# Layer 1: output batch epilogue on the Vector engine split into five parts and spread over the tiles of the next head's body

A Trainium2 kernel in raw Bass, reviewed for correctness before it was run.

## The reference

~~~python
import numpy as np
import jax
import jax.numpy as jnp
def _softmax(x, axis=-1):
    return jax.nn.softmax(x, axis=axis)
def _gelu(x):
    return jax.nn.gelu(x, approximate=True)
def _silu(x):
    return jax.nn.silu(x)
def _sigmoid(x):
    return jax.nn.sigmoid(x)
def _layernorm(x, axis=-1, eps=1e-05):
    m = jnp.mean(x, axis=axis, keepdims=True)
    v = jnp.var(x, axis=axis, keepdims=True)
    return (x - m) / jnp.sqrt(v + eps)
def _scatter_add(tgt, idx, src, axis=0):
    return tgt.at[idx].add(src)
def _segment_sum(src, seg, n):
    return jax.ops.segment_sum(src, seg, n)
kernel_name = 'mk_adj_resnorm_d2_adj_r2_51872e'
def setup_inputs(seed: int=0):
    np.random.seed(seed)
    _w = jnp.asarray
    def _rec_inputs():
        import jax
        import jax.numpy as jnp
        _gk = jax.random.key(seed)
        x = -0.000929 + 1 * jax.random.normal(jax.random.fold_in(_gk, 1), (8, 1024, 64), jnp.float32)
        _a = jax.random.bernoulli(jax.random.fold_in(_gk, 2), 0.00195312, (1024, 1024))
        _a = jnp.logical_or(_a, jnp.swapaxes(_a, -1, -2))
        _a = jnp.logical_or(_a, jnp.eye(1024, dtype=bool))
        _af = _a.astype(jnp.float32)
        adj = _af
        return (x, adj)
    x, adj = _rec_inputs()
    def _L0_gnn_setup():
        import jax, jax.numpy as jnp
        import numpy as np
        NEG = -1000000000.0
        key = jax.random.key(seed)
        ks = jax.random.split(key, 14)
        B, N, E, NF, NH = (8, 1024, 64, 64, 64)
        x = jax.random.normal(ks[0], (B, N, NF), dtype=jnp.float32)
        base = jax.nn.one_hot(jax.random.randint(ks[1], (N,), 0, E), E, dtype=jnp.float32)
        extra = (jax.random.uniform(ks[2], (N, E)) < 0.03).astype(jnp.float32)
        H = jnp.clip(base + extra, 0.0, 1.0)
        adj = (jax.random.uniform(ks[3], (N, N)) < 0.01).astype(jnp.float32)
        adj = jnp.clip(adj + jnp.eye(N, dtype=jnp.float32), 0.0, 1.0)
        s_in = 1.0 / np.sqrt(NF)
        s_h = 1.0 / np.sqrt(NH)
        W = jax.random.normal(ks[4], (NF, NH), dtype=jnp.float32) * s_in
        W_ind = jax.random.normal(ks[5], (NF, NH), dtype=jnp.float32) * s_in
        a_node = jax.random.normal(ks[6], (NH,), dtype=jnp.float32) * s_h
        a_gn = jax.random.normal(ks[7], (NH,), dtype=jnp.float32) * s_h
        a_ge = jax.random.normal(ks[8], (NH,), dtype=jnp.float32) * s_h
        fcW = jax.random.normal(ks[9], (NH, 2 * NH), dtype=jnp.float32) * s_h
        fcb = jnp.zeros((2 * NH,), dtype=jnp.float32)
        av = jax.random.normal(ks[10], (2 * NH,), dtype=jnp.float32) / np.sqrt(2 * NH)
        return {'x': x, 'H': H, 'adj': adj, 'nhid': NH, 'W': W, 'W_ind': W_ind, 'a_node': a_node, 'a_gn': a_gn, 'a_ge': a_ge, 'fcW': fcW, 'fcb': fcb, 'av': av}
    _L0_gnn_all = _L0_gnn_setup()
    _L0_gnn_in = {k: v for k, v in _L0_gnn_all.items() if k in ('H', 'W', 'W_ind', 'a_node', 'a_gn', 'a_ge', 'fcW', 'fcb', 'av')}
    del _L0_gnn_all
    def _L1_gnn_setup():
        import jax, jax.numpy as jnp
        import numpy as np
        NEG_INF = -1e+16
        def gat_layer(x, graph, W, b):
            h = x @ W
            s = jnp.einsum('bnd,bmd->bnm', h, h) * graph
            s = jnp.where(s == 0.0, NEG_INF, s)
            a = jax.nn.softmax(s, axis=2)
            return jnp.einsum('bnm,bmd->bnd', a, h) + b
        key = jax.random.key(seed)
        k1, k2, k3, k4, k5, k6 = jax.random.split(key, 6)
        B, N, C_IN, HID, HEADS, C_OUT = (16, 512, 64, 128, 8, 64)
        flow_x = jax.random.normal(k1, (B, N, C_IN), dtype=jnp.float32)
        graph = jax.random.randint(k2, (N, N), 0, 2).astype(jnp.float32)
        Wh = jax.random.normal(k3, (HEADS, C_IN, HID), dtype=jnp.float32)
        bh = jax.random.normal(k4, (HEADS, HID), dtype=jnp.float32)
        W_out = jax.random.normal(k5, (HID * HEADS, C_OUT), dtype=jnp.float32)
        b_out = jax.random.normal(k6, (C_OUT,), dtype=jnp.float32)
        return {'flow_x': flow_x, 'graph': graph, 'Wh': Wh, 'bh': bh, 'W_out': W_out, 'b_out': b_out}
    _L1_gnn_all = _L1_gnn_setup()
    _L1_gnn_in = {k: v for k, v in _L1_gnn_all.items() if k in ('Wh', 'bh', 'W_out', 'b_out')}
    del _L1_gnn_all
    return {'x': x, 'adj': adj, 'L0_gnn_H': _L0_gnn_in['H'], 'L0_gnn_W': _L0_gnn_in['W'], 'L0_gnn_W_ind': _L0_gnn_in['W_ind'], 'L0_gnn_a_node': _L0_gnn_in['a_node'], 'L0_gnn_a_gn': _L0_gnn_in['a_gn'], 'L0_gnn_a_ge': _L0_gnn_in['a_ge'], 'L0_gnn_fcW': _L0_gnn_in['fcW'], 'L0_gnn_fcb': _L0_gnn_in['fcb'], 'L0_gnn_av': _L0_gnn_in['av'], 'L1_gnn_Wh': _L1_gnn_in['Wh'], 'L1_gnn_bh': _L1_gnn_in['bh'], 'L1_gnn_W_out': _L1_gnn_in['W_out'], 'L1_gnn_b_out': _L1_gnn_in['b_out']}
def reference(x, adj, L0_gnn_H, L0_gnn_W, L0_gnn_W_ind, L0_gnn_a_node, L0_gnn_a_gn, L0_gnn_a_ge, L0_gnn_fcW, L0_gnn_fcb, L0_gnn_av, L1_gnn_Wh, L1_gnn_bh, L1_gnn_W_out, L1_gnn_b_out):
    import jax
    import jax.numpy as jnp
    def _L0_gnn_ref(x, H, adj, nhid, W, W_ind, a_node, a_gn, a_ge, fcW, fcb, av):
        import jax, jax.numpy as jnp
        import numpy as np
        NEG = -1000000000.0
        h = x @ W
        maskEN = H.T
        s = jax.nn.leaky_relu(h @ a_node, 0.2)
        logits = jnp.where(maskEN[None, :, :] > 0, s[:, None, :], NEG)
        alpha = jax.nn.softmax(logits, axis=-1)
        agg = jnp.einsum('ben,bnf->bef', alpha, h)
        beta = jax.nn.sigmoid((h @ a_gn)[:, None, :] + (agg @ a_ge)[:, :, None])
        all_he = beta[..., None] * h[:, None, :, :] + (1.0 - beta[..., None]) * agg[:, :, None, :]
        deg = jnp.maximum(adj.sum(-1), 1.0)[:, None]
        industry = jnp.einsum('nm,bmf->bnf', adj / deg, x @ W_ind)
        all_he = jax.nn.elu(all_he)
        he = jax.nn.elu(agg)
        def attn_scores(f):
            return jnp.tanh(f @ fcW + fcb) @ av
        se = attn_scores(he)
        logits2 = jnp.where(H[None, :, :] > 0, se[:, None, :], NEG)
        coefs1 = jax.nn.softmax(logits2, axis=-1)
        g = jnp.einsum('bne,benf->bnf', coefs1, all_he)
        pair = jnp.stack([industry, g], axis=2)
        coefs2 = jax.nn.softmax(attn_scores(pair), axis=-1)
        out = jnp.einsum('bnk,bnkf->bnf', coefs2, pair)
        return out
    def _L1_gnn_ref(flow_x, graph, Wh, bh, W_out, b_out):
        import jax, jax.numpy as jnp
        import numpy as np
        NEG_INF = -1e+16
        def gat_layer(x, graph, W, b):
            h = x @ W
            s = jnp.einsum('bnd,bmd->bnm', h, h) * graph
            s = jnp.where(s == 0.0, NEG_INF, s)
            a = jax.nn.softmax(s, axis=2)
            return jnp.einsum('bnm,bmd->bnd', a, h) + b
        heads = jax.vmap(lambda W, b: gat_layer(flow_x, graph, W, b))(Wh, bh)
        H, B, N, D = heads.shape
        cat = jnp.moveaxis(heads, 0, 2).reshape(B, N, H * D)
        x = jax.nn.leaky_relu(cat, negative_slope=0.01)
        out = gat_layer(x, graph, W_out, b_out)
        return jax.nn.leaky_relu(out, negative_slope=0.01)
    x = _layernorm(x + _L0_gnn_ref(x, L0_gnn_H, adj, 64, L0_gnn_W, L0_gnn_W_ind, L0_gnn_a_node, L0_gnn_a_gn, L0_gnn_a_ge, L0_gnn_fcW, L0_gnn_fcb, L0_gnn_av), axis=-1)
    x = _layernorm(x + _L1_gnn_ref(x, adj, L1_gnn_Wh, L1_gnn_bh, L1_gnn_W_out, L1_gnn_b_out), axis=-1)
    return x
_drawn_inputs = setup_inputs
def setup_inputs(seed=0):
    import zlib
    import numpy as np
    out = dict(_drawn_inputs(seed))
    spreads = {'L0_gnn_fcb': (0.0, 0.8)}
    factors = {'L0_gnn_a_ge': 3.797, 'L1_gnn_b_out': 7.49}
    for name, (base, spread) in spreads.items():
        noise = np.random.default_rng([zlib.crc32(name.encode()), seed]).standard_normal(out[name].shape)
        drawn = base * np.exp(spread * noise) if base else spread * noise
        out[name] = jnp.asarray(drawn.astype(out[name].dtype))
    for name, factor in factors.items():
        out[name] = (out[name] * factor).astype(out[name].dtype)
    return out
~~~

## The kernel before

This version passed the check below.

Parts that the change does not touch are left out, as marked.

~~~python
from contextlib import ExitStack
import concourse.bass as bass
from concourse import mybir
ALU = mybir.AluOpType
ACT = mybir.ActivationFunctionType
AX = mybir.AxisListType
F32 = mybir.dt.float32
F16 = mybir.dt.float16
BF16 = mybir.dt.bfloat16
P = 128
B, N, F = 8, 1024, 64
E = 64
NT = N // P
HEADS, HID = 8, 128
HALF = 512
K2 = E // 2
OFF_EDGE = 1.0e9
OFF_GRAPH = -float(2 ** 53)
EPS = 1e-5
BIG = 3.0e38
class Net:
    pass
def setup(nc, g, s):
    with ExitStack() as ctx:
        def sb(name, shape, dt=F32):
            return ctx.enter_context(nc.sbuf_tensor(name, shape, dt))
        def sem(name):
            return ctx.enter_context(nc.semaphore(name))
        ps = ctx.enter_context(nc.psum_tensor("ps_setup", [P, 8, HALF], F32))
# ... lines 30 to 53 left out
        WEIGHTS = 15
        with nc.Block() as block:
# ... lines 56 to 90 left out
            def _(dve):
                dve.wait_ge(ident_ready, 1)
                nc.vector.tensor_copy(s.ident16[:, :], s.ident[:, :]).then_inc(stacked, 1)
                nc.vector.tensor_tensor(s.twice[:, :], s.ident[:, 0:F], s.ident[:, F:P], ALU.add).then_inc(stacked, 1)
                dve.wait_ge(stacked, 2)
                nc.vector.tensor_copy(
                    s.pick[:, :, :, :],
                    s.twice[:, :].rearrange("p (j k) -> p k j", j=2).unsqueeze(3).broadcast_to([P, K2, 2, F])).then_inc(stacked, 1)
                dve.wait_ge(loaded_w, 16 * WEIGHTS)
                nc.vector.tensor_copy(s.w_hi[:, :, :], wh[:, :, :]).then_inc(wa_ready, 1)
                dve.wait_ge(wa_ready, 1)
                nc.vector.tensor_tensor(s.w_lo[:, :, :], wh[:, :, :], s.w_hi[:, :, :], ALU.subtract).then_inc(stacked, 1)
                nc.vector.tensor_copy(s.wout_hi[:, :, :], wout[:, :, :]).then_inc(wout_ready, 1)
                dve.wait_ge(wout_ready, 1)
                nc.vector.tensor_tensor(s.wout_lo[:, :, :], wout[:, :, :], s.wout_hi[:, :, :], ALU.subtract).then_inc(stacked, 1)
                nc.vector.tensor_copy(s.anode[:, :], cols[:, 0:1].broadcast_to([F, E])).then_inc(stacked, 1)
                nc.vector.tensor_copy(s.agn[:, :], cols[:, 1:2].broadcast_to([F, P])).then_inc(stacked, 1)
                nc.vector.tensor_copy(s.age[:, :], cols[:, 2:3]).then_inc(stacked, 1)
                nc.vector.tensor_copy(s.av[:, :], avc[:, 0:1].broadcast_to([P, P])).then_inc(stacked, 1)
                nc.vector.tensor_scalar(s.nav[:, :], avc[:, 0:1].broadcast_to([P, F]), -1.0, None, ALU.mult).then_inc(stacked, 1)
                nc.vector.tensor_scalar(s.mask[:, :, :], hrow[:, :, :], 0.0, None, ALU.is_gt).then_inc(mask_ready, 1)
                dve.wait_ge(mask_ready, 1)
                nc.vector.tensor_scalar(s.off[:, :, :], s.mask[:, :, :], 1.0, OFF_EDGE, ALU.subtract, ALU.mult).then_inc(stacked, 1)
                dve.wait_ge(whT_psum, 1)
                nc.vector.tensor_copy(whT[:, :, :, :],
# ... lines 116 to 119 left out
                dve.wait_ge(maskT_ready, 1)
                nc.vector.tensor_scalar(s.offT[:, :], s.maskT[:, :], 1.0, OFF_EDGE, ALU.subtract, ALU.mult).then_inc(stacked, 1)
                dve.wait_ge(gram_psum, 1)
                gp = ps[:, 1:3, :].rearrange("p a n -> p (a n)")
                nc.vector.tensor_copy(s.gram[:, :], gp).then_inc(gram_hi, 1)
                dve.wait_ge(gram_hi, 1)
                nc.vector.tensor_tensor(s.gram[F:P, :], gp[F:P, :], s.gram[F:P, :], ALU.subtract).then_inc(gram_hi, 1)
                for t in range(NT):
                    dve.wait_ge(loaded_adj, 16 * NT)
                    nc.vector.tensor_scalar(s.offgraph[:, t, :], adj[:, t, :], 0.0, OFF_GRAPH, ALU.is_equal, ALU.mult).then_inc(stacked, 1)
                    nc.vector.tensor_reduce(deg[:, t:t + 1], adj[:, t, :], AX.X, ALU.add).then_inc(deg_step, 1)
                dve.wait_ge(deg_step, NT)
                nc.vector.tensor_scalar(deg[:, :], deg[:, :], 1.0, None, ALU.max).then_inc(deg_step, 1)
                dve.wait_ge(deg_step, NT + 1)
                nc.vector.reciprocal(rdeg[:, :], deg[:, :]).then_inc(deg_step, 1)
# ... lines 135 to 142 left out
                for t in range(NT):
                    dve.wait_ge(ind_psum, t + 1)
                    nc.vector.tensor_scalar(s.industry[:, t, :], ps[:, t % 2, :], rdeg[:, t:t + 1], None, ALU.mult).then_inc(ind_ready, 1)
            @block.scalar
            def _(act):
# ... lines 148 to 202 left out
def layer0(nc, s):
    with ExitStack() as ctx:
        def sb(name, shape, dt=F32):
            return ctx.enter_context(nc.sbuf_tensor(name, shape, dt))
        def sem(name):
            return ctx.enter_context(nc.semaphore(name))
        ps = ctx.enter_context(nc.psum_tensor("ps_layer0", [P, 8, HALF], F32))
        def banks(a, rows=P):
            return ps[0:rows, a:a + 2, :].rearrange("p a n -> p (a n)")
        GATES, COEFS, SUMS, MISC = 0, 2, 4, 6
        BUFS = 4
        LAG_W, LAG_SUM = 3, 4
# ... lines 215 to 234 left out
        S = {n: sem("l0_" + n) for n in names}
        misc_full, misc_free = sem("l0_misc_full"), sem("l0_misc_free")
        PREP = "xT h2T s h2 alT agg q fc se p cT cbB".split()
        TAIL = "ind fi fg d oT".split()
        BOTH = "ind xT h2T s h2 fi alT agg q fc se p fg cT d cbB oT".split()
# ... lines 240 to 263 left out
        with nc.Block() as block:
            @block.sync
            def _(sp):
                def fetch_x(n):
                    sp.dma_start(xb[:, :, :], s.X[:, bass.ds(n * NT, NT), :]).then_inc(S["xb_rdy"], 16)
                def slot(ph, k):
                    if ph.prep and k == 0:
# ... lines 271 to 273 left out
                    if ph.run and k == 12:
                        if ph.tail:
                            sp.wait_ge(misc_full, ph.use["ind"] + 1)
                        sp.dma_start(ib[:, :, :], s.industry[:, :, bass.ds(ph.b * F, F)]).then_inc(S["ib_rdy"], 16)
                in_order(sp, slot)
            @block.gpsimd
            def _(pool):
                def slot(ph, k):
                    i = K2 * ph.b + k
                    if ph.run:
                        pool.wait_ge(exp_rdy, i + 1)
                        nc.gpsimd.tensor_tensor(rb[:, k % BUFS, :], rb[:, k % BUFS, :], vb[:, k % BUFS, :], ALU.add).then_inc(added, 1)
                in_order(pool, slot)
            @block.scalar
# ... lines 288 to 347 left out
            def _(dve):
                def slot(ph, k):
                    b, use, i = ph.b, ph.use, K2 * ph.b + k
                    if ph.run:
# ... lines 352 to 354 left out
                        nc.vector.scalar_tensor_tensor(out=vb[:, k % BUFS, :], in0=h2T[:, ph.par, :], scalar=aggc[:, ph.par, k:k + 1],
                                                       in1=banks(GATES), op0=ALU.subtract, op1=ALU.mult).then_inc(gated, 1)
                    late = ph.lagging(k, LAG_W)
                    if late:
# ... lines 359 to 362 left out
                    if ph.prev and k == LAG_SUM - 1:
                        dve.wait_ge(summed, K2 * b)
                        nc.vector.scalar_tensor_tensor(out=gT[:, :], in0=banks(SUMS, F), scalar=-1.0, in1=glin[:, 1 - ph.par, :],
                                                       op0=ALU.add, op1=ALU.add).then_inc(S["gT_rdy"], 1)
                    if ph.tail:
                        finish(ph, k)
                    if ph.prep:
                        prepare(ph, k)
                def finish(ph, k):
                    b, use = ph.b, ph.use
                    if k == 28:
                        dve.wait_ge(misc_free, use["d"] + 1)
                        nc.vector.tensor_tensor(iT[:, :], iT[:, :], gT[:, :], ALU.subtract).then_inc(S["df_rdy"], 1)
                        nc.vector.tensor_scalar(sg[:, :], sg[:, :], 0.5, 0.5, ALU.mult, ALU.add).then_inc(S["sg_rdy"], 1)
                    if k == 29:
                        dve.wait_ge(S["df_rdy"], b)
                        dve.wait_ge(S["sg_rdy"], b)
                        nc.vector.tensor_tensor(sg[:, :], sg[:, :], iT[:, :], ALU.mult).then_inc(S["dfs_rdy"], 1)
                        dve.wait_ge(S["dfs_rdy"], b)
                        nc.vector.tensor_tensor(sg[:, :], sg[:, :], gT[:, :], ALU.add).then_inc(S["o_rdy"], 1)
                    if k == 31:
                        dve.wait_ge(misc_full, use["oT"] + 1)
                        rows = s.X[:, bass.ds((b - 1) * NT, NT), :]
                        nc.vector.tensor_tensor(rows, ps[:, MISC, :].rearrange("p (t f) -> p t f", t=NT), rows, ALU.add).then_inc(misc_free, 1)
                def prepare(ph, k):
                    b, use, nxt = ph.b, ph.use, 1 - ph.par
# ... lines 389 to 392 left out
                    if k == 7:
                        dve.wait_ge(misc_free, use["s"] + 1)
                        nc.vector.scalar_tensor_tensor(out=al[:, :], in0=z[:, :], scalar=0.2, in1=z[:, :], op0=ALU.mult,
                                                       op1=ALU.max).then_inc(S["leaked"], 1)
                        step("leaked")
                        nc.vector.tensor_tensor(z[:, :], al[:, :], s.maskT[:, :], ALU.mult).then_inc(S["masked"], 1)
# ... lines 399 to 403 left out
                    if k == 10:
                        step("al_exp")
                        nc.vector.reciprocal(arec[:, :], asum[:, :]).then_inc(S["arec_rdy"], 1)
                        step("arec_rdy")
                        nc.vector.tensor_scalar(al[:, :], al[:, :], arec[:, 0:1], None, ALU.mult).then_inc(S["al_rdy"], 1)
                    if k == 11:
                        full("alT")
                        nc.vector.tensor_copy(alT[:, :, :].rearrange("p t e -> p (t e)"), ps[:, MISC, :]).then_inc(misc_free, 1)
                    if k == 13:
# ... lines 413 to 415 left out
                        nc.vector.tensor_copy(aggc[F:P, nxt, :], ps[F:P, MISC + 1, K2:E]).then_inc(S["aggc_rdy"], 1)
                        nc.vector.tensor_copy(aggT[:, :, :], ps[0:F, MISC + 1, 0:E].unsqueeze(1).broadcast_to([F, 2, E])).then_inc(misc_free, 1)
                        step("aggc_rdy")
                        nc.vector.tensor_scalar(nagg[:, nxt, :], aggc[:, nxt, :], -1.0, None, ALU.mult)
                    if k == 15:
                        full("q")
                        nc.vector.tensor_scalar(qh[:, :], ps[:, MISC, 0:1], 0.5, None, ALU.mult).then_inc(misc_free, 1)
                        step("e_rdy")
                        nc.vector.tensor_tensor(ur[:, :], aggT[:, 0, :], r64[:, :], ALU.add).then_inc(S["ur_rdy"], 1)
                        step("ur_rdy")
                        nc.vector.scalar_tensor_tensor(out=heT[:, :], in0=e64[:, :], scalar=-1.0, in1=ur[:, :], op0=ALU.add,
                                                       op1=ALU.add).then_inc(S["he_rdy"], 1)
                    if k == 18:
                        full("se")
                        nc.vector.tensor_tensor(l2[:, :, :], ps[:, MISC, 0:E].unsqueeze(1).broadcast_to([P, NT, E]), s.mask[:, :, :],
                                                ALU.mult).then_inc(misc_free, 1)
                        dve.wait_ge(misc_free, use["se"] + 1)
                        nc.vector.tensor_tensor(l2[:, :, :], l2[:, :, :], s.off[:, :, :], ALU.add).then_inc(S["l2b"], 1)
                    if k == 19:
                        step("l2b")
                        nc.vector.tensor_reduce(cmx[:, :], l2[:, :, :], AX.X, ALU.max).then_inc(S["l2m"], 1)
                        step("l2m")
                        nc.vector.tensor_tensor(l2[:, :, :], l2[:, :, :], cmx[:, :].unsqueeze(2).broadcast_to([P, NT, E]),
                                                ALU.subtract).then_inc(S["l2c"], 1)
                    if k == 21:
                        dve.wait_ge(misc_free, use["p"] + 1)
                        nc.vector.tensor_scalar(beta[:, :], beta[:, :], 0.5, 0.5, ALU.mult, ALU.add).then_inc(S["be_rdy"], 1)
                        step("be_rdy")
                        nc.vector.tensor_copy(bst[:, nxt, :], beta[:, :]).then_inc(S["bhi_rdy"], 1)
                    if k == 22:
                        step("l2_exp")
                        nc.vector.tensor_reduce(csum[:, :], l2[:, :, :], AX.X, ALU.add).then_inc(S["l2s"], 1)
                        step("l2s")
                        nc.vector.reciprocal(crec[:, :], csum[:, :]).then_inc(S["l2r"], 1)
# ... lines 450 to 454 left out
                    if k == 24:
                        step("bhi_rdy")
                        nc.vector.tensor_tensor(bst[F:P, nxt, :], beta[F:P, :], bst[F:P, nxt, :], ALU.subtract).then_inc(S["bst_rdy"], 1)
                    if k == 25:
                        dve.wait_ge(misc_free, use["cT"] + 1)
                        nc.vector.tensor_tensor(cb[:, :], cT[0:E, :], beta[0:E, :], ALU.mult).then_inc(S["cb_rdy"], 1)
                        nc.vector.tensor_copy(cst[:, nxt, :], cT[:, :]).then_inc(S["chi_rdy"], 1)
                    if k == 26:
                        step("cb_rdy")
                        nc.vector.tensor_tensor(cob[:, :], cT[0:E, :], cb[:, :], ALU.subtract).then_inc(S["cob_rdy"], 1)
                    if k == 27:
                        step("chi_rdy")
                        nc.vector.tensor_tensor(cst[F:P, nxt, :], cT[F:P, :], cst[F:P, nxt, :], ALU.subtract).then_inc(S["cst_rdy"], 1)
                    if k == 30:
                        full("cbB")
# ... lines 470 to 472 left out
            def _(pe):
                def wide(bank, lhsT, rhs, start=True, stop=True, rows=P):
                    for half in range(2):
                        last = nc.tensor.matmul(ps[0:rows, bank + half, :], lhsT, rhs[:, half * HALF:(half + 1) * HALF],
# ... lines 477 to 480 left out
                def slot(ph, k):
# ... lines 482 to 497 left out
                    if late:
# ... lines 499 to 505 left out
                        pe.wait_ge(weighted, i_late + 1)
                        wide(SUMS, s.twice[:, :], rb[:, j % BUFS, :], start=False, stop=(j == K2 - 1), rows=F).then_inc(summed, 1)
                    if ph.tail:
                        finish(ph, k)
# ... lines 510 to 516 left out
                def transposed(source):
                    for t in range(NT):
                        last = nc.tensor.transpose(ps[0:F, MISC + t // 4, (t % 4) * P:(t % 4 + 1) * P], source[:, t, :], s.ident[:, :])
                    last.then_inc(misc_full, 1)
                def finish(ph, k):
                    b = ph.b
                    if k == 0:
# ... lines 524 to 546 left out
                def prepare(ph, k):
# ... lines 548 to 557 left out
                    if k == 6:
                        freed(ph, "s")
                        wide(MISC, s.anode[:, :], h2T[0:F, nxt, :], rows=E).then_inc(misc_full, 1)
                    if k == 8:
                        freed(ph, "h2")
# ... lines 563 to 600 left out
                    if k == 29:
                        step("cb_rdy")
                        freed(ph, "cbB")
                        wide(MISC, s.ones[0:E, 0:F], cb[:, :], rows=F).then_inc(misc_full, 1)
                in_order(pe, slot)
def norm(nc, s, name):
    with ExitStack() as ctx:
        def sb(n, shape, dt=F32):
            return ctx.enter_context(nc.sbuf_tensor(f"{name}_{n}", shape, dt))
        def sem(n):
            return ctx.enter_context(nc.semaphore(f"{name}_{n}"))
        T = B * NT
        sq, mean, var, root, rec = sb("squares", [P, T, F]), sb("mean", [P, T]), sb("var", [P, T]), sb("root", [P, T]), sb("rec", [P, T])
        summed, meaned, centred, squared, square_sum, shifted, rooted, inverted, normed = (
            sem(n) for n in ("summed", "meaned", "centred", "squared", "square_sum", "shifted", "rooted", "inverted", "normed"))
        def over_f(a):
            return a[:, :].unsqueeze(2).broadcast_to([P, T, F])
        with nc.Block() as block:
            @block.vector
            def _(dve):
                nc.vector.tensor_reduce(mean[:, :], s.X[:, :, :], AX.X, ALU.add).then_inc(summed, 1)
                dve.wait_ge(summed, 1)
                nc.vector.tensor_scalar(mean[:, :], mean[:, :], 1.0 / F, None, ALU.mult).then_inc(meaned, 1)
                dve.wait_ge(meaned, 1)
                nc.vector.tensor_tensor(s.X[:, :, :], s.X[:, :, :], over_f(mean), ALU.subtract).then_inc(centred, 1)
                dve.wait_ge(squared, 1)
                nc.vector.tensor_reduce(var[:, :], sq[:, :, :], AX.X, ALU.add).then_inc(square_sum, 1)
                dve.wait_ge(square_sum, 1)
                nc.vector.tensor_scalar(var[:, :], var[:, :], 1.0 / F, EPS, ALU.mult, ALU.add).then_inc(shifted, 1)
                dve.wait_ge(rooted, 1)
                nc.vector.reciprocal(rec[:, :], root[:, :]).then_inc(inverted, 1)
                dve.wait_ge(inverted, 1)
                nc.vector.tensor_tensor(s.X[:, :, :], s.X[:, :, :], over_f(rec), ALU.mult).then_inc(normed, 1)
            @block.scalar
            def _(act):
                act.wait_ge(centred, 1)
                nc.scalar.activation(sq[:, :, :], s.X[:, :, :], ACT.Square).then_inc(squared, 1)
                act.wait_ge(shifted, 1)
                nc.scalar.activation(root[:, :], var[:, :], ACT.Sqrt).then_inc(rooted, 1)
def layer1(nc, s, out):
    with ExitStack() as ctx:
        def sb(name, shape, dt=F32):
            return ctx.enter_context(nc.sbuf_tensor(name, shape, dt))
        def pb(name, shape, dt=F32):
            return ctx.enter_context(nc.psum_tensor(name, shape, dt))
        def sem(name):
            return ctx.enter_context(nc.semaphore(name))
# ... lines 648 to 685 left out
        USE_END = use_switch(B - 1) + 3
        def reused(i, buffers):
            return not (isinstance(i, int) and i < buffers)
        def in_order(eng, steps):
            def batch(b, after_out, has_next):
                q = first_q(b)
                steps.head_0(b, q, after_out)
# ... lines 693 to 707 left out
        with nc.Block() as block:
# ... lines 709 to 716 left out
            def _(pe):
# ... lines 718 to 790 left out
                def body(q, src, nxt, ready, prev, extra):
                    for t in range(NT):
# ... lines 793 to 800 left out
                        if t > 0:
                            if t == 1 and reused(q, 1):
                                pe.wait_ge(z_ready, q)
                            mix(q, src, t - 1)
                        elif prev is not None:
                            mix(q - 1, prev, NT - 1)
                class Steps:
                    def start(self):
# ... lines 809 to 814 left out
                        for t in range(3):
                            score(0, head[0], t)
                    def head_0(self, b, q, after_out):
                        use = use_base(b)
                        def extra(t):
# ... lines 820 to 894 left out
            def _(act):
# ... lines 896 to 923 left out
                def bias(h, half, use):
                    act.wait_ge(misc_full, use + 1)
                    act.nop(nofuse=True)
                    nc.scalar.activation(cv[:, half, :], misc[:, :], ACT.Identity, bias=s.bh[:, bass.ds(h, 1)]).then_inc(misc_free, 1)
                def queries_out(use):
                    act.wait_ge(misc_free, use)
                    nc.scalar.copy(output.y[0:F, :], output.xh[0:F, :])
                    nc.scalar.copy(output.y[F:P, :], output.xl[F:P, :]).then_inc(y_out, 1)
                def body(q, src, nxt, extra):
                    for t in range(NT):
# ... lines 934 to 941 left out
                def root(first, last):
                    act.wait_ge(n_shift, last)
                    part = var_all[:, first * NT:last * NT]
                    nc.scalar.activation(part, part, ACT.Sqrt).then_inc(n_root, 1)
                class Steps:
                    def start(self):
# ... lines 948 to 951 left out
                        for t in range(2):
                            expo(0, head[0], t)
                            hi(0, t)
                    def head_0(self, b, q, after_out):
                        use = use_base(b)
                        def extra(t):
# ... lines 958 to 1023 left out
            def _(dve):
                def mask(q, t):
                    i = NT * q + t
                    dve.wait_ge(scored, i + 1)
                    if reused(i, 4):
                        dve.wait_ge(exped, i - 3)
                    dve.nop(nofuse=True)
                    nc.vector.tensor_tensor_reduce(tb[:, t % 4, :], ps_s[:, t % 2, :], s.offgraph[:, t, :], -1.0, BIG, ALU.add,
                                                   ALU.min, nm[:, t % 4:t % 4 + 1]).then_inc(masked, 1)
                def keep(q, t):
                    i = NT * q + t
                    dve.wait_ge(turned, i + 1)
                    if reused(i, 2):
                        dve.wait_ge(mixed, i - 1)
                    start = 0 if t % 2 else HALF
                    nc.vector.tensor_copy(pt[:, t % 2, 2 * start:2 * N].bitcast(F32), ps_t[:, start:N]).then_inc(kept_lo, 1)
                def queries_lo(b, h, half, src):
                    dve.wait_ge(y_hi, 16 * b + 2 * h + half + 1)
                    lo = src.y[F:P, half * HALF:(half + 1) * HALF]
                    nc.vector.tensor_tensor(lo, misc[F:P, :], lo, ALU.subtract).then_inc(misc_free, 1)
                def split_x(b):
                    rows, xs = s.X[:, bass.ds(b * NT, NT), :], head[0].xs
                    nc.vector.tensor_copy(xs[:, 0, :, :, :], rows.unsqueeze(2).broadcast_to([P, NT, 2, F])).then_inc(x_hi, 1)
                    dve.wait_ge(x_hi, b + 1)
                    for j in range(2):
                        last = nc.vector.tensor_tensor(xs[:, 1, :, j, :], rows, xs[:, 0, :, j, :], ALU.subtract)
                    last.then_inc(x_split, 1)
                def split_h2(b, use):
                    rows, xs = misc[:, :].rearrange("p (t f) -> p t f", t=NT), output.xs
                    dve.wait_ge(misc_full, use + 1)
                    nc.vector.tensor_copy(xs[:, 0, :, :, :], rows.unsqueeze(2).broadcast_to([P, NT, 2, F])).then_inc(h2_hi, 1)
                    dve.wait_ge(h2_hi, b + 1)
                    for j in range(2):
                        last = nc.vector.tensor_tensor(xs[:, 1, :, j, :], rows, xs[:, 0, :, j, :], ALU.subtract)
                    last.then_inc(misc_free, 1)
                def normalise(q, src):
                    dve.wait_ge(mixed, NT * q + NT)
                    nc.vector.reciprocal(rr[:, :], src.sums).then_inc(z_rec, 1)
                    dve.wait_ge(z_rec, q + 1)
                    nc.vector.tensor_tensor(zf[:, :, :], acc[:, :].rearrange("p (t f) -> p t f", t=NT),
                                            rr[:, :].unsqueeze(2).broadcast_to([P, NT, F]), ALU.mult).then_inc(z_ready, 1)
                def leak(n, h, half, use):
                    dve.wait_ge(misc_free, use + 1)
                    dve.wait_ge(cat_split, 2 * n + half + 1)
                    for to in (catf[:, half, :], cat_part(0, h, half)):
                        last = nc.vector.scalar_tensor_tensor(out=to, in0=cv[:, half, :], scalar=0.01, in1=cv[:, half, :],
                                                              op0=ALU.mult, op1=ALU.max)
                    last.then_inc(cat_ready, 1)
                def finish(b, q):
                    normalise(q, output)
                    dve.wait_ge(z_ready, q + 1)
                    nc.vector.tensor_tensor(ob[:, :, :], zf[:, :, :], s.bout[:, :].unsqueeze(1).broadcast_to([P, NT, F]), ALU.add).then_inc(o_bias, 1)
                    dve.wait_ge(o_bias, b + 1)
                    nc.vector.scalar_tensor_tensor(out=zf[:, :, :], in0=ob[:, :, :], scalar=0.01, in1=ob[:, :, :], op0=ALU.mult,
                                                   op1=ALU.max).then_inc(o_leak, 1)
                    dve.wait_ge(o_leak, b + 1)
                    rows = s.X[:, bass.ds(b * NT, NT), :]
                    nc.vector.tensor_tensor(ob[:, :, :], rows, zf[:, :, :], ALU.add).then_inc(out_added, 1)
                    def over_f(a):
                        return a[:, :].unsqueeze(2).broadcast_to([P, NT, F])
                    dve.wait_ge(out_added, b + 1)
                    nc.vector.tensor_reduce(mean[:, :], ob[:, :, :], AX.X, ALU.add).then_inc(n_sum, 1)
                    dve.wait_ge(n_sum, b + 1)
                    nc.vector.tensor_scalar(mean[:, :], mean[:, :], 1.0 / F, None, ALU.mult).then_inc(n_mean, 1)
                    dve.wait_ge(n_mean, b + 1)
                    nc.vector.tensor_tensor(ob[:, :, :], ob[:, :, :], over_f(mean), ALU.subtract).then_inc(n_centred, 1)
                    dve.wait_ge(n_centred, b + 1)
                    nc.vector.tensor_tensor(zf[:, :, :], ob[:, :, :], ob[:, :, :], ALU.mult).then_inc(n_squared, 1)
                    dve.wait_ge(n_squared, b + 1)
                    nc.vector.tensor_reduce(var[:, :], zf[:, :, :], AX.X, ALU.add).then_inc(n_var, 1)
                    dve.wait_ge(n_var, b + 1)
                    nc.vector.tensor_scalar(var_all[:, bass.ds(b * NT, NT)], var[:, :], 1.0 / F, EPS, ALU.mult, ALU.add).then_inc(n_shift, 1)
                    nc.vector.tensor_scalar(rows, ob[:, :, :], 1.0, None, ALU.mult)
                def invert(first, last):
                    part = var_all[:, first * NT:last * NT]
                    dve.wait_ge(n_root, last - B + 2)
                    nc.vector.reciprocal(part, part).then_inc(n_inverse, 1)
                    dve.wait_ge(n_inverse, last - B + 2)
                def scale(b):
                    rows = s.X[:, b * NT:(b + 1) * NT, :]
                    nc.vector.tensor_tensor(rows, rows, var_all[:, b * NT:(b + 1) * NT].unsqueeze(2).broadcast_to([P, NT, F]),
                                            ALU.mult).then_inc(normed, 1)
                def body(q, src, nxt, extra):
                    for t in range(NT):
                        keep(q, t)
                        if t + 3 < NT:
                            mask(q, t + 3)
                        elif nxt:
                            mask(q + 1, t + 3 - NT)
                        extra(t)
                class Steps:
                    def start(self):
                        split_x(0)
                        queries_lo(0, 0, 0, head[0])
                        queries_lo(0, 0, 1, head[0])
                        for t in range(3):
                            mask(0, t)
                    def head_0(self, b, q, after_out):
                        use = use_base(b)
                        def extra(t):
                            if t == 0 and after_out:
                                finish(b - 2, q - 1)
                            if is_0(b) and t in (1, 2):
                                queries_lo(b, 1, t - 1, head[1])
                            if not is_0(b) and t in (0, 1):
                                queries_lo(b, 1, t, head[1])
                            if not is_0(b) and t == 7:
                                split_h2(b - 1, use + 2)
                        body(q, head[0], True, extra)
                    def head_h(self, b, q, h, par):
                        use = use_head(b, h)
                        def extra(t):
                            if t == 0:
                                normalise(q - 1, head[1 - par])
                            if t in (1, 2):
                                queries_lo(b, h + 1, t - 1, head[1 - par])
                            if t in (5, 6):
                                leak(8 * b + h - 1, h - 1, t - 5, use + t - 2)
                        body(q, head[par], True, extra)
                    def head_7(self, b, q):
                        use = use_head(b, 7)
                        def extra(t):
                            if t == 0:
                                normalise(q - 1, head[0])
                            if t in (5, 6):
                                leak(8 * b + 6, 6, t - 5, use + (0 if is_0(b) else 2) + t - 4)
                        body(q, head[1], not is_0(b), extra)
                    def out(self, b, q, has_next):
                        use = use_switch(b)
                        def extra(t):
                            if t == 0:
                                normalise(q - 1, head[1])
                                if has_next:
                                    split_x(b + 1)
                            if has_next and t in (3, 4):
                                queries_lo(b + 1, 0, t - 3, head[0])
                            if t in (6, 7):
                                leak(8 * b + 7, 7, t - 6, use + (4 if has_next else 0) + t - 5)
                        body(q, output, has_next, extra)
                    def switch(self, b, q):
                        use = use_switch(b)
                        normalise(q - 1, head[1])
                        split_x(b + 1)
                        queries_lo(b + 1, 0, 0, head[0])
                        queries_lo(b + 1, 0, 1, head[0])
                        for t in range(3):
                            mask(q, t)
                        leak(8 * b + 7, 7, 0, use + 5)
                        leak(8 * b + 7, 7, 1, use + 6)
                    def end(self, q):
                        finish(B - 2, q - 1)
                        split_h2(B - 1, USE_END)
                        for t in range(3):
                            mask(q, t)
                        def extra(t):
                            if t == 1:
                                invert(0, B - 1)
                            if t > 0:
                                scale(t - 1)
                        body(q, output, False, extra)
                        finish(B - 1, q)
                        invert(B - 1, B)
                        scale(B - 1)
                in_order(dve, Steps())
            @block.gpsimd
            def _(pool):
                def lo(q, t):
                    i = NT * q + t
                    if reused(i, 4):
                        pool.wait_ge(turned, i - 3)
                    pool.wait_ge(hi_done, i + 1)
                    nc.gpsimd.tensor_tensor(pl[:, t % 4, :], pbuf[:, t % 4, :], ph[:, t % 4, :], ALU.subtract).then_inc(lo_done, 1)
                def split_z(n, q):
                    pool.wait_ge(z_ready, q + 1)
                    pool.nop(nofuse=True)
                    nc.gpsimd.tensor_scalar(zs[:, :, 0, :], zf[:, :, :], 1.0, 0.0, ALU.mult, ALU.add).then_inc(z_hi, 1)
                    pool.wait_ge(z_hi, n + 1)
                    nc.gpsimd.tensor_tensor(zs[:, :, 1, :], zf[:, :, :], zs[:, :, 0, :], ALU.subtract).then_inc(z_split, 1)
                def split_cat(n, h, half):
                    pool.wait_ge(cat_ready, 2 * n + half + 1)
                    nc.gpsimd.tensor_tensor(cat_part(1, h, half), catf[:, half, :], cat_part(0, h, half), ALU.subtract).then_inc(cat_split, 1)
                def body(q, nxt, extra):
                    for t in range(NT):
                        if t + 2 < NT:
                            lo(q, t + 2)
                        elif nxt:
                            lo(q + 1, t + 2 - NT)
                        extra(t)
                class Steps:
                    def start(self):
                        pool.nop(nofuse=True).then_inc(cat_split, 2)
                        lo(0, 0)
                        lo(0, 1)
                    def head_0(self, b, q, after_out):
                        def extra(t):
                            if t == 0 and not is_0(b):
                                split_cat(8 * b - 1, 7, 1)
                        body(q, True, extra)
                    def head_h(self, b, q, h, par):
                        def extra(t):
                            if t == 1:
                                split_z(8 * b + h - 1, q - 1)
                            if t in (6, 7):
                                split_cat(8 * b + h - 1, h - 1, t - 6)
                        body(q, True, extra)
                    def head_7(self, b, q):
# ... lines 1230 to 1253 left out
def build(nc, g, out):
    with ExitStack() as ctx:
        def sb(name, shape, dt=F32):
            return ctx.enter_context(nc.sbuf_tensor(name, shape, dt))
# ... lines 1258 to 1276 left out
_INS = {"x": "x", "adj": "adj", "L0_gnn_H": "H", "L0_gnn_W": "W", "L0_gnn_W_ind": "W_ind", "L0_gnn_a_node": "a_node",
        "L0_gnn_a_gn": "a_gn", "L0_gnn_a_ge": "a_ge", "L0_gnn_fcW": "fcW", "L0_gnn_fcb": "fcb", "L0_gnn_av": "av",
        "L1_gnn_Wh": "Wh", "L1_gnn_bh": "bh", "L1_gnn_W_out": "W_out", "L1_gnn_b_out": "b_out"}
def kernel(**inputs):
# ... lines 1281 to 1286 left out
    for name, short in _INS.items():
        a = _np.ascontiguousarray(inputs[name])
        arrays[f"in_{name}"] = a
        g.__dict__[short] = nc.dram_tensor(f"in_{name}", a.shape, _mybir.dt.from_np(a.dtype), kind="ExternalInput").ap()
    out = nc.dram_tensor("out", (B, N, F), F32, kind="ExternalOutput").ap()
# ... lines 1292 to 1295 left out
~~~

## The change

The epilogue of each output batch (bias, leaky ReLU, residual add, layer-norm statistics) used to run as one long dependent chain of Vector instructions after the first tile of the next batch's head 0. It held up the `keep` and `mask` work that the other engines wait for. The change cuts `finish` into five parts, issued after tiles 0 to 4 of that body, so the chain latency between one part and the next is overlapped with other Vector work. The centred rows now go straight into `s.X` and are squared from there, which removes the closing copy from `ob`.

~~~diff
--- before.py
+++ after.py
@@ -1068,33 +1068,35 @@
                     for to in (catf[:, half, :], cat_part(0, h, half)):
                         last = nc.vector.scalar_tensor_tensor(out=to, in0=cv[:, half, :], scalar=0.01, in1=cv[:, half, :],
                                                               op0=ALU.mult, op1=ALU.max)
                     last.then_inc(cat_ready, 1)
-                def finish(b, q):
-                    normalise(q, output)
-                    dve.wait_ge(z_ready, q + 1)
-                    nc.vector.tensor_tensor(ob[:, :, :], zf[:, :, :], s.bout[:, :].unsqueeze(1).broadcast_to([P, NT, F]), ALU.add).then_inc(o_bias, 1)
-                    dve.wait_ge(o_bias, b + 1)
-                    nc.vector.scalar_tensor_tensor(out=zf[:, :, :], in0=ob[:, :, :], scalar=0.01, in1=ob[:, :, :], op0=ALU.mult,
-                                                   op1=ALU.max).then_inc(o_leak, 1)
-                    dve.wait_ge(o_leak, b + 1)
+                def finish(b, q, part):
                     rows = s.X[:, bass.ds(b * NT, NT), :]
-                    nc.vector.tensor_tensor(ob[:, :, :], rows, zf[:, :, :], ALU.add).then_inc(out_added, 1)
-                    def over_f(a):
-                        return a[:, :].unsqueeze(2).broadcast_to([P, NT, F])
-                    dve.wait_ge(out_added, b + 1)
-                    nc.vector.tensor_reduce(mean[:, :], ob[:, :, :], AX.X, ALU.add).then_inc(n_sum, 1)
-                    dve.wait_ge(n_sum, b + 1)
-                    nc.vector.tensor_scalar(mean[:, :], mean[:, :], 1.0 / F, None, ALU.mult).then_inc(n_mean, 1)
-                    dve.wait_ge(n_mean, b + 1)
-                    nc.vector.tensor_tensor(ob[:, :, :], ob[:, :, :], over_f(mean), ALU.subtract).then_inc(n_centred, 1)
-                    dve.wait_ge(n_centred, b + 1)
-                    nc.vector.tensor_tensor(zf[:, :, :], ob[:, :, :], ob[:, :, :], ALU.mult).then_inc(n_squared, 1)
-                    dve.wait_ge(n_squared, b + 1)
-                    nc.vector.tensor_reduce(var[:, :], zf[:, :, :], AX.X, ALU.add).then_inc(n_var, 1)
-                    dve.wait_ge(n_var, b + 1)
-                    nc.vector.tensor_scalar(var_all[:, bass.ds(b * NT, NT)], var[:, :], 1.0 / F, EPS, ALU.mult, ALU.add).then_inc(n_shift, 1)
-                    nc.vector.tensor_scalar(rows, ob[:, :, :], 1.0, None, ALU.mult)
+                    if part == 0:
+                        normalise(q, output)
+                        dve.wait_ge(z_ready, q + 1)
+                        nc.vector.tensor_tensor(ob[:, :, :], zf[:, :, :], s.bout[:, :].unsqueeze(1).broadcast_to([P, NT, F]), ALU.add).then_inc(o_bias, 1)
+                    if part == 1:
+                        dve.wait_ge(o_bias, b + 1)
+                        nc.vector.scalar_tensor_tensor(out=zf[:, :, :], in0=ob[:, :, :], scalar=0.01, in1=ob[:, :, :], op0=ALU.mult,
+                                                       op1=ALU.max).then_inc(o_leak, 1)
+                        dve.wait_ge(o_leak, b + 1)
+                        nc.vector.tensor_tensor(ob[:, :, :], rows, zf[:, :, :], ALU.add).then_inc(out_added, 1)
+                    if part == 2:
+                        dve.wait_ge(out_added, b + 1)
+                        nc.vector.tensor_reduce(mean[:, :], ob[:, :, :], AX.X, ALU.add).then_inc(n_sum, 1)
+                        dve.wait_ge(n_sum, b + 1)
+                        nc.vector.tensor_scalar(mean[:, :], mean[:, :], 1.0 / F, None, ALU.mult).then_inc(n_mean, 1)
+                    if part == 3:
+                        dve.wait_ge(n_mean, b + 1)
+                        nc.vector.tensor_tensor(rows, ob[:, :, :], mean[:, :].unsqueeze(2).broadcast_to([P, NT, F]), ALU.subtract).then_inc(n_centred, 1)
+                        dve.wait_ge(n_centred, b + 1)
+                        nc.vector.tensor_tensor(zf[:, :, :], rows, rows, ALU.mult).then_inc(n_squared, 1)
+                    if part == 4:
+                        dve.wait_ge(n_squared, b + 1)
+                        nc.vector.tensor_reduce(var[:, :], zf[:, :, :], AX.X, ALU.add).then_inc(n_var, 1)
+                        dve.wait_ge(n_var, b + 1)
+                        nc.vector.tensor_scalar(var_all[:, bass.ds(b * NT, NT)], var[:, :], 1.0 / F, EPS, ALU.mult, ALU.add).then_inc(n_shift, 1)
                 def invert(first, last):
                     part = var_all[:, first * NT:last * NT]
                     dve.wait_ge(n_root, last - B + 2)
                     nc.vector.reciprocal(part, part).then_inc(n_inverse, 1)
@@ -1120,10 +1122,10 @@
                             mask(0, t)
                     def head_0(self, b, q, after_out):
                         use = use_base(b)
                         def extra(t):
-                            if t == 0 and after_out:
-                                finish(b - 2, q - 1)
+                            if after_out and t < 5:
+                                finish(b - 2, q - 1, t)
                             if is_0(b) and t in (1, 2):
                                 queries_lo(b, 1, t - 1, head[1])
                             if not is_0(b) and t in (0, 1):
                                 queries_lo(b, 1, t, head[1])
@@ -1170,9 +1172,10 @@
                             mask(q, t)
                         leak(8 * b + 7, 7, 0, use + 5)
                         leak(8 * b + 7, 7, 1, use + 6)
                     def end(self, q):
-                        finish(B - 2, q - 1)
+                        for part in range(5):
+                            finish(B - 2, q - 1, part)
                         split_h2(B - 1, USE_END)
                         for t in range(3):
                             mask(q, t)
                         def extra(t):
@@ -1180,9 +1183,10 @@
                                 invert(0, B - 1)
                             if t > 0:
                                 scale(t - 1)
                         body(q, output, False, extra)
-                        finish(B - 1, q)
+                        for part in range(5):
+                            finish(B - 1, q, part)
                         invert(B - 1, B)
                         scale(B - 1)
                 in_order(dve, Steps())
             @block.gpsimd
~~~

## The check

The check is the build for the chip, then a run in the instruction-level simulator with its race detector on. The run must end, and the outputs must be finite and agree with the reference within bounds. The ways it can end:

A. it passes
B. a data race: two accesses to the same memory (SBUF, PSUM or DRAM) that nothing orders, a PSUM bank conflict among them
C. a semaphore race: a wait that different increments can meet, or an increment or clear that is not ordered with a wait and can change what the wait sees
D. deadlock or hang: instructions wait on each other for ever, whether the build finds the cycle, the simulator stops, or the run times out
E. NaN or inf turns up in an output or on the way
F. wrong values: finite, but they differ from the reference by more than the check allows
G. a read of memory that was never written or still holds another tile's data, or an access out of bounds
H. the build refuses the kernel: no space, an operand or instruction that the hardware rules do not allow, or a check of the builder such as low-precision accumulation
I. the chip stops the program with an error

## The review, before the run

**Order of parts.** In `head_0`, `if after_out and t < 5: finish(b - 2, q - 1, t)` issues parts 0 to 4 once each, because `body` runs `extra(t)` for t = 0..7. The two calls in `end` loop `for part in range(5)`. Batches 0..5 finish in `head_0` of b = 2..7, and batches 6 and 7 finish in `end`. Every semaphore of the chain (`o_bias`, `o_leak`, `out_added`, `n_sum`, `n_mean`, `n_centred`, `n_squared`, `n_var`, `n_shift`) still gets exactly one increment per batch. The waits at `b + 1` therefore still name the right increment.

**`zf`, the place of least trust.** It is scratch here, and GpSimd also reads it in `split_z`.
- Part 0 writes it through `normalise(q, output)`, at the same program point and behind the same `mixed` wait as before.
- Part 1 overwrites it after `o_bias`, which completes its reader.
- Part 3 overwrites it with squares. The earlier reader, the residual add, is closed by `dve.wait_ge(out_added, b + 1)` in part 2.
- Part 4 reads it and waits on `n_var`.
- The next writer is `normalise(q - 1, ...)` at t = 0 of the following `head_h`, after all eight tiles of `head_0`.
- No `split_z` is issued for an output pass in the code shown. The one for head 0 waits for the later `z_ready`. The scratch now lives through t = 4, and nothing else in `head_0` touches `zf`.

**`ob`.** It is written in parts 0 and 1, reduced in part 2 and read by the subtract in part 3. `n_centred` closes that last read before the next batch's part 0.

**`s.X` rows.** Part 1 reads the rows, and `out_added` is waited for in part 2, before part 3 writes them. The squaring reads `rows` after `dve.wait_ge(n_centred, b + 1)`. `split_x` works on other batches' rows and is not issued in this body; `scale` comes only in `end`. The old copy carried no semaphore, while the new write does, so ordering is tighter.

**`mean`, `var`, `var_all`.** The `mean` chain is `n_sum`, `n_mean`, `n_centred`, all waited for. `var` is read by the instruction that increments `n_shift`. Its next writer is a batch later, behind many Vector waits, as before. `n_shift` reaches 7 after `finish(6)` and 8 after `finish(7)`, which serves ACT's `act.wait_ge(n_shift, last)`.

**Deadlock.** Of the semaphores incremented in `finish`, the visible waits of other engines are on `z_ready` (PE, GpSimd) and `n_shift` (ACT). `z_ready` stays in part 0 at t = 0, so PE's `pe.wait_ge(z_ready, q)` at t = 1 before reusing `acc` is met as before. `n_shift` moves to t = 4, but `root` belongs to the end phase. `queries_lo`, `keep` and `mask` move earlier relative to parts 1 to 4 and depend on none of them.

**PSUM.** Only `normalise` touches PSUM in this chain, and it did not move. `misc`, `ps_s` and `ps_t` keep their own semaphores.

**Build rules.** `tensor_tensor(zf, rows, rows, mult)` has two register-offset operands and a register wait. Layer 0 already issues `tensor_tensor(rows, ps..., rows, ALU.add)` with two dynamic operands after a wait, so the form appears accepted. The unused `rows` view in parts 0, 2 and 4 emits no data instruction. All operands start at partition 0, and shapes are [P, 8, 64]. The parameter `part` does not clash with the local `part` in `invert`.

**Numerics.** The subtract, square, reduce and scale use the same fp32 values in the same order. The dropped step was a multiply by 1.0.

**Residual doubt.** The hidden allocation lines could alias `ob` or `zf` with something live during tiles 1 to 4. The names and sizes (2 KiB per partition each) give no sign of that. Register pressure from interleaved dynamic offsets is a smaller doubt.

Chances: A 92%, B 3%, C 0.5%, D 1%, E 0.5%, F 1%, G 0.5%, H 1%, I 0.5%.

Forecast: A

## The result

The version passed the check.

## Why

The version passed the build and the simulator with its race detector on. The shown lines account for that as follows.

**`zf` stays in use across five tiles.** `normalise(q, output)` still writes it in part 0, at tile 0, behind `dve.wait_ge(mixed, NT * q + NT)`.
- Part 1 overwrites it after `dve.wait_ge(o_bias, b + 1)`, which completes the bias add that read it.
- Part 2 opens with `dve.wait_ge(out_added, b + 1)`. That completes the residual add, the last reader before part 3 writes the squares.
- Part 4 waits for `n_squared` before the reduction and for `n_var` after it.
- The next writer shown is `normalise(q - 1, head[1 - par])` at `t == 0` of the next `head_h`. `head_0` runs t = 0..7 and part 4 runs at t = 4, so the scratch is free by then.
- The `split_z` that follows, in `head_h` at `t == 1`, waits for the z_ready increment of that later `normalise`, so it cannot read the squares.

Part 1 or part 3, which write `zf`, placed after that `normalise` could have overwritten z before GpSimd split it.

**The rows of `s.X` are now written in part 3 instead of by the last copy.** Part 1 reads the rows. `out_added` is waited for in part 2, before the subtract writes them. `dve.wait_ge(n_centred, b + 1)` stands between that write and the squaring. Without that wait the squaring would read the rows with no semaphore ordering it behind the subtract. `scale` reads the rows only in `end`, after every finish of that batch.

**Counts.** `if after_out and t < 5` issues parts 0 to 4 once each, since `extra` is called for eight values of t. Each of the two loops in `end` issues five. The `b - 2` argument, with the call in `end` for `B - 2` and the one for `B - 1`, gives one increment per semaphore per batch: six batches in `head_0` and two in `end`. `n_shift` then reaches 7 before ACT's `root` for the first seven batches and 8 before the last. The root call sites are left out; `dve.wait_ge(n_root, last - B + 2)` with last = 7 and last = 8 matches this.

With `t < 4`, part 4 would have been lost for those six batches. `n_var` would then be short: the first part 4 in `end` would stand in code order at `dve.wait_ge(n_var, b + 1)` with b = 6, that is 7, while only one increment had been issued. The Vector engine would wait there for ever.

**No new wait cycle.** Of the semaphores that `finish` raises, other engines are shown waiting on `z_ready` and `n_shift`. `z_ready` did not move; PE's `pe.wait_ge(z_ready, q)` at t = 1 is met by part 0 at t = 0. `n_shift` moved later, but the shown wait on it is in `root`, which serves the normalisation in `end`. `keep`, `mask` and `queries_lo` wait on nothing that parts 1 to 4 raise.

**Numbers.** The subtract, the square, the reduction and the scale work on the same values as before, provided `ob` and `s.X` are both fp32, the default dtype of `sb`; their allocation lines are left out. The removed step multiplied by 1.0.

**Not settled.** The allocation lines, the callers in `in_order`, and parts of the PE, ACT and GpSimd code are left out, so the absence of another user of `zf` or `ob` rests there on the pass. No variant with a wait removed, a part lost or a part moved was run, so the failures described above are not run. No timing is shown, so whether the spreading saves time is open.

## On a chip

The pass does not show whether the split shortens the run on a chip, nor the effect of Vector and GpSimd sharing SBUF ports while both work in this body; no timing is shown. On order, the Trainium skill's page "VectorE: DVE Perf Modes" reports stale reads on trn2 between consecutive Vector instructions with no semaphore, and the read-after-write edges of this chain each carry a wait in the code.

## The review in hindsight

The forecast was right. The deciding step was following `zf` as scratch through t = 4 to its next writer, "`normalise(q - 1, ...)` at t = 0 of the following `head_h`", and closing each reuse with a named wait. The placement of `z_ready` in part 0, before PE's wait at t = 1, closed the `z_ready` half of the deadlock question; the `n_shift` half rested on `root` serving the end phase.

One point was left looser than the rest. For `var` the review says the next writer comes "behind many Vector waits, as before" and names none. No line shown makes the Vector engine wait on `n_shift`. What appears to cover it is in-order execution with the next batch's waits in between, such as `dve.wait_ge(n_sum, b + 1)` on a later instruction; naming that line would have made the step checkable. The edge was the same in the earlier version, which passed, so it did not bear on the result.

## What to carry to other kernels

When a dependent chain of Vector instructions is cut up and spread over other work, list each scratch buffer it holds and find the first writer or reader that now falls inside the longer span; each reuse needs a wait or an explicit drain that completes the last access. Count the parts per trip for every call site, including the prologue and the tail, so that each semaphore still gets one increment per item. Check which increments other engines wait on, and keep those at their old place or show that no wait issued before them depends on work that stands behind their waiters. Keep the semaphore wait between dependent Vector instructions, since program order alone does not make the read safe on trn2.
